# A change to a kernel

A Trainium2 kernel in Tile. Each change is traced through the code before it is run; then its result is given, and at the end why.

## The kernel

This version passes the check below. Parts that the changes do not touch are left out, as marked.

~~~python
from contextlib import ExitStack
from itertools import chain
import concourse.bass as bass
import concourse.tile as tile
from concourse import mybir
from concourse.masks import make_identity
from concourse._compat import with_exitstack
F32 = mybir.dt.float32
I32 = mybir.dt.int32
BF16 = mybir.dt.bfloat16
AF = mybir.ActivationFunctionType
ALU = mybir.AluOpType
# ... lines 13 to 15 left out
P = 128
B = 4
S = 128
NG = 4
NK = 9
NL = NK * NG
# ... lines 22 to 24 left out
PADW = S + 2
# ... lines 26 to 28 left out
NQ = 4
DQ = P // NQ
WCAT = 4 * P + P
RY, RX = 3, 4
SY, SX = RY + 2, RX + 2
# ... lines 34 to 39 left out
NYB = S // RY + 1
# ... lines 41 to 44 left out
OW = PADW + 2
# ... lines 46 to 92 left out
    nc.vector.tensor_copy(wide[:, 1], d.unsqueeze(2).to_broadcast([P, NGN, GS]))
    col = psum.tile([P, 2], F32, name="gn_ps2", tag="gn_ps")
    for i in range(2):
        nc.tensor.matmul(
            col[:, i : i + 1], lhsT=wide[:, i].rearrange("p g r -> p (g r)"),
            rhs=c.mean[:, 0:1], start=True, stop=True,
        )
    mvp = work.tile([P, 2], F32, name="gf_mvp")
    nc.vector.tensor_copy(mvp, col)
    return scale_shift(nc, c, keep, mvp[:, 0:1], mvp[:, 1:2], tag)
def gn_part(nc, c, work, keep, psum, stats, tag, at="gn_ps"):
    mv = stats
    mean_ps = psum.tile([P, 1], F32, name="gn_ps3", tag=at)
    nc.tensor.matmul(mean_ps, lhsT=c.gmean, rhs=mv[:, 0:1], start=True, stop=True)
    mean = keep.tile([P, 1], F32, name=f"m_{tag}")
    nc.vector.tensor_copy(mean, mean_ps)
    d = work.tile([P, 1], F32, name="gp_d")
    nc.vector.tensor_tensor(d, mv[:, 0:1], mean, ALU.subtract)
    nc.vector.tensor_tensor(d, d, d, ALU.mult)
    nc.vector.tensor_tensor(d, d, mv[:, 1:2], ALU.add)
    var_ps = psum.tile([P, 1], F32, name="gn_ps4", tag=at)
    nc.tensor.matmul(var_ps, lhsT=c.gmean, rhs=d, start=True, stop=True)
    var = work.tile([P, 1], F32, name="gp_var")
    nc.vector.tensor_copy(var, var_ps)
    return (mean, *scale_shift(nc, c, keep, mean, var, tag))
def gn_steps(nc, c, work, keep, psum, stats, tag, got):
    n = stats.shape[2]
    mv = work.tile([P, NGN, 2], F32, name="gf_mv")
    for g in range(NGN):
        nc.vector.bn_aggr(mv[:, g, :], stats[:, g, :, :].rearrange("p n s -> p (n s)", n=n))
        if g % 8 == 7:
            yield
    mean_bc = psum.tile([P, NGN], F32, name="gn_ps", tag="gn_ps")
    mcol = work.tile([P, NGN], F32, name="gf_mcol")
    nc.vector.tensor_copy(mcol, mv[:, :, 0])
    yield
    nc.tensor.matmul(mean_bc, lhsT=c.mean, rhs=mcol, start=True, stop=True)
    yield
    d = work.tile([P, NGN], F32, name="gf_d")
    nc.vector.tensor_tensor(d, mcol, mean_bc, ALU.subtract)
    nc.vector.tensor_tensor(d, d, d, ALU.mult)
    nc.vector.tensor_tensor(d, d, mv[:, :, 1], ALU.add)
    wide = work.tile([P, 2, NGN, GS], F32, name="gf_wide")
    nc.vector.tensor_copy(wide[:, 0], mcol.unsqueeze(2).to_broadcast([P, NGN, GS]))
    nc.vector.tensor_copy(wide[:, 1], d.unsqueeze(2).to_broadcast([P, NGN, GS]))
    yield
    col = psum.tile([P, 2], F32, name="gn_ps2", tag="gn_ps")
    for i in range(2):
        nc.tensor.matmul(
            col[:, i : i + 1], lhsT=wide[:, i].rearrange("p g r -> p (g r)"),
            rhs=c.mean[:, 0:1], start=True, stop=True,
        )
    yield
    mvp = work.tile([P, 2], F32, name="gf_mvp")
    nc.vector.tensor_copy(mvp, col)
    yield
    got.extend(scale_shift(nc, c, keep, mvp[:, 0:1], mvp[:, 1:2], tag))
    yield
def deform_layer(tc, c, small, x, w_off, b_off, w_def, x1, tabs, offs, offys):
    nc = tc.nc
    RC = 16
    RO = 4
    LOAD_STEPS = 3
    with ExitStack() as ctx:
        wp = ctx.enter_context(tc.tile_pool(name="l0w", bufs=1))
        ps_g = ctx.enter_context(tc.tile_pool(name="l0ps_g", bufs=1, space=PSUM))
        ps_t = ctx.enter_context(tc.tile_pool(name="l0ps_t", bufs=1, space=PSUM))
        ps_v = ctx.enter_context(tc.tile_pool(name="l0ps_v", bufs=2, space=PSUM))
        ps_c = ctx.enter_context(tc.tile_pool(name="l0ps_c", bufs=1, space=PSUM))
        NPY, NPX = RY + 1, RX
        NPH = NPY + NPX
        KS = 3
        keep = ctx.enter_context(tc.tile_pool(name="l0keep", bufs=2))
        one = ctx.enter_context(tc.tile_pool(name="l0one", bufs=1))
        two = ctx.enter_context(tc.tile_pool(name="l0two", bufs=2))
        three = ctx.enter_context(tc.tile_pool(name="l0three", bufs=3))
        woff = wp.tile([P, 2 * NL], F32, name="woff")
        boff = wp.tile([2 * NL, 1], F32, name="boff")
        wdef = wp.tile([P, NK, P], F32, name="wdef")
        wsum = wp.tile([2 * NL, 1], F32, name="wsum")
# ... lines 173 to 179 stand in the diff
        pixels = [wp.tile([P, NXB + 1, CG], F32, name=f"pixels_{i}") for i in range(3)]
        parts = wp.tile([2 * NL, NPART, RO * OW], BF16, name="parts")
        def rims():
            zero = two.tile([P, 2 * SX * P], F32, name="zero", tag="x1c")
            nc.vector.memset(zero, 0.0)
            zoff = zero[0 : 2 * NL - NLY, 0 : NPART * OW].bitcast(BF16)
            zoff = zoff.rearrange("p (n l) -> p n l", n=NPART)
            row = (NXB + 1) * CG
            for b in range(B):
                for ch, r0, n in ((0, CH - 2, 2), (S // CH + 1, 0, 1)):
                    for g in range(NG):
                        nc.scalar.dma_start(
                            tabs[b][ch, g, r0 : r0 + n].rearrange("r s x c -> (r s) (x c)"),
                            zero[0 : n * SX, 0:row],
                        )
                for xb, s0, s1 in ((0, 0, 2), (NXB, 2, SX)):
                    for sx in range(s0, s1):
                        nc.scalar.dma_start(
                            tabs[b][1 : S // CH + 1, :, :, sx, xb, :].rearrange(
                                "h g r c -> (h g r) c"
                            ),
                            zero[0:S, 0:P].rearrange("p (i c) -> p i c", c=CG),
                        )
                rows_ = offs[b].rearrange("(p n) l -> p n l", n=NPART)
                nc.scalar.dma_start(rows_[:, :, 0 : 2 * OW], zoff)
                nc.scalar.dma_start(rows_[:, :, (S + 2) * OW :], zoff)
                for r0 in (0, S + 2):
                    nc.scalar.dma_start(
                        offys[b][:, r0 : r0 + 2].rearrange("p r k c -> p (r k c)"),
                        zero[0 : 2 * NG, 0 : 2 * KS * OW],
                    )
        def tables():
            def lanes(t):
                return t.rearrange("p (g s) -> p g s", s=LG)[:, :, 0:NS].rearrange(
                    "p g (y x) -> p g y x", x=SX
                )
            downi = one.tile([1, RY, LANES], I32, name="downi", tag="rows")
            nc.gpsimd.memset(downi, 0)
            for i in range(RY):
                nc.gpsimd.iota(
                    lanes(downi[:, i]), pattern=[[0, NG], [-1, SY], [0, SX]], base=1 + i,
                    channel_multiplier=0,
                )
            down = one.tile([1, RY, LANES], F32, name="down", tag="rest")
            nc.gpsimd.tensor_copy(down, downi)
            awayi = two.tile([NG, NPH, LANES], I32, name="awayi", tag="x1c")
            nc.gpsimd.memset(awayi, 64)
            for i in range(NPY):
                nc.gpsimd.iota(
                    lanes(awayi[:, i]), pattern=[[0, NG], [1, SY], [0, SX]], base=-1 - i,
                    channel_multiplier=0,
                )
            for i in range(NPX):
                nc.gpsimd.iota(
                    lanes(awayi[:, NPY + i]), pattern=[[0, NG], [0, SY], [1, SX]], base=-1 - i,
                    channel_multiplier=0,
                )
            away = two.tile([NG, NPH, LANES], F32, name="away", tag="x1c")
            nc.gpsimd.tensor_copy(away, awayi)
            nc.gpsimd.affine_select(
                out=away, in_=away, pattern=[[0, NPH], [1, LANES]], compare_op=ALU.is_ge,
                fill=64.0, base=0, channel_multiplier=-LG,
            )
            nc.gpsimd.affine_select(
                out=away, in_=away, pattern=[[0, NPH], [-1, LANES]], compare_op=ALU.is_ge,
                fill=64.0, base=NS - 1, channel_multiplier=LG,
            )
            picks = one.tile([NG, 3, 4, 32], F32, name="picks", tag="rows")
            for i, sign in enumerate((1.0, -1.0, -1.0)):
                nc.gpsimd.memset(picks[:, i], sign)
            for i in range(2):
                first = 1 + NSPLIT * i
                nc.gpsimd.affine_select(
                    out=picks[:, i], in_=picks[:, i], pattern=[[0, 4], [1, 32]],
                    compare_op=ALU.is_ge, fill=0.0, base=-first, channel_multiplier=-NPART,
                )
                nc.gpsimd.affine_select(
                    out=picks[:, i], in_=picks[:, i], pattern=[[0, 4], [-1, 32]],
                    compare_op=ALU.is_ge, fill=0.0, base=first + NSPLIT - 1,
                    channel_multiplier=NPART,
                )
            nc.gpsimd.affine_select(
                out=picks[:, 2], in_=picks[:, 2], pattern=[[0, 4], [-1, 32]],
                compare_op=ALU.is_ge, fill=0.0, base=0, channel_multiplier=0,
            )
            for t in (*places, last):
                nc.gpsimd.memset(t, 1.0)
            for t in (wide, parts):
                nc.gpsimd.memset(t, 0.0)
            yield
            lane_ps = ps_g.tile([LANES, RY], F32, name="lane_ps", tag="gn_ps")
            for i in range(RY):
                nc.tensor.matmul(
                    lane_ps[:, i : i + 1], lhsT=down[:, i], rhs=c.ones[0:1, 0:1],
                    start=True, stop=True,
                )
            nc.vector.tensor_copy(lane_y, lane_ps)
            picks16 = one.tile([NG, 3, P], BF16, name="picks16", tag="ve")
            nc.vector.tensor_copy(picks16, picks.rearrange("g k q r -> g k (q r)"))
            kinds = three.tile([NG, 3, NPH * LANES], BF16, name="kinds", tag="v")
            flat = away.rearrange("g i l -> g (i l)")
            nc.vector.tensor_scalar(kinds[:, 2], flat, 0.0, None, ALU.is_equal)
            nc.vector.scalar_tensor_tensor(
                kinds[:, 0], flat, -1.0, kinds[:, 2], ALU.is_equal, ALU.subtract
            )
            nc.vector.scalar_tensor_tensor(
                kinds[:, 1], flat, 1.0, kinds[:, 0], ALU.is_equal, ALU.add
            )
            nc.vector.tensor_tensor(kinds[:, 1], kinds[:, 1], kinds[:, 2], ALU.subtract)
            to = spread.rearrange("p i l -> p (i l)")
            n = NPH * LANES // 2
            tp = ps_t.tile([P, KS + 1, 512], F32, name="t_ps")
            for h in range(2):
                at = slice(h * n, (h + 1) * n)
                for i in range(3):
                    nc.tensor.matmul(
                        tp[:, h, 0:n], lhsT=picks16[:, i], rhs=kinds[:, i, at],
                        start=i == 0, stop=i == 2,
                    )
                nc.scalar.copy(to[:, at], tp[:, h, 0:n])
            wsum_ps = ps_g.tile([2 * NL, 1], F32, name="wsum_ps", tag="gn_ps")
            nc.tensor.matmul(wsum_ps, lhsT=woff, rhs=c.ones[:, 0:1], start=True, stop=True)
            nc.vector.tensor_copy(wsum, wsum_ps)
            yield
        scales = {}
        def counted(b, dense):
            stats = one.tile([P, NGN, S // RC, 6], F32, name="stats0")
            for r in range(S // RC):
                if dense:
                    xc = three.tile([P, RC, S], F32, name="xc", tag="v")
                else:
                    xc = one.tile([P, RC, S], F32, name="xin")
                nc.sync.dma_start(xc, x[b, :, r * RC : (r + 1) * RC, :])
                for _ in range(1 if dense else LOAD_STEPS):
                    yield
                for g in range(NGN):
                    nc.vector.bn_stats(stats[:, g, r, :], xc[:, :, g * GS : (g + 1) * GS])
                    if g % 8 == 7:
                        yield
            if not dense:
                look_ahead(b)
            got = []
            yield from gn_steps(nc, c, one, keep, ps_g, stats, "x", got)
            _, s, t = got
            across = ps_g.tile([2 * NL, 2, P], F32, name="st_ps", tag="gn_ps")
            for i, v in enumerate((s, t)):
                diag = one.tile([P, P], F32, name=f"diag_{i}")
                nc.vector.tensor_scalar(diag, c.ident, v, None, ALU.mult)
                nc.tensor.matmul(
                    across[:, i], lhsT=c.ones[:, 0 : 2 * NL], rhs=diag, start=True, stop=True
                )
            yield
            st = keep.tile([2 * NL, 2, P], F32, name="st")
            nc.vector.tensor_copy(st, across)
            koff = keep.tile([2 * NL, S], F32, name="koff")
            nc.vector.tensor_scalar(koff, st[:, 1], wsum, boff, ALU.mult, ALU.add)
            scales[b] = (s, t, st, koff)
            yield
        def prepared(b, y0):
# ... lines 339 to 345 stand in the diff
                    rows = one.tile([P, NG, CH, CG], F32, name="rows")
                pt = ps_g.tile([P, RO, P], F32, name="img_ps", tag="gn_ps")
                for i in range(RO):
                    nc.tensor.transpose(pt[:, i], xc[:, h + i, :], c.ident)
                yield
                h0 = h % (2 * RO)
                nc.scalar.activation(
                    rows[:, :, h0 : h0 + RO], pt.rearrange("p r (g c) -> p g r c", g=NG),
                    AF.Identity, bias=t, scale=s,
                )
                if h0:
                    ch = (y0 + h) // CH + 1
                    for q in range(RX):
                        src = rows[q:S:RX].rearrange("x g r c -> x (g r) c")
                        for sx, x0 in ((q + 2, 0), (q - 2, 1)):
                            if sx >= 0:
                                nc.sync.dma_start(
                                    table[ch, :, :, sx, x0 : x0 + NXB, :].rearrange(
                                        "g r x c -> x (g r) c"
# ... lines 365 to 370 stand in the diff
                if h + RO == RC:
                    look_ahead(b)
                yield
                off = wide[:, :, 2 : S + 2]
                nc.vector.tensor_tensor(
                    off, po, st[:, 0].unsqueeze(1).to_broadcast([2 * NL, RO, S]), ALU.mult
                )
                nc.gpsimd.tensor_tensor(
                    off, off, koff.unsqueeze(1).to_broadcast([2 * NL, RO, S]), ALU.add
                )
                yield
                n = (b * S + y0 + h) // RO
                def to(i):
                    return parts[:, i].rearrange("p (r c) -> p r c", c=OW)[:, :, 2 : S + 2]
                def high(t, c0):
                    halves = t.rearrange("p r c -> p (r c)").bitcast(BF16)
                    halves = halves.rearrange("p (r c two) -> p r c two", r=RO, two=2)
                    return halves[:, :, c0 : c0 + S, 1]
                rest = one.tile([2 * NL, RO, S], F32, name="rest")
                nc.scalar.copy(to(0), high(wide, 2))
                nc.gpsimd.tensor_tensor(rest, off, high(wide, 2), ALU.subtract)
                r0 = y0 + h + 2
                for kx in range(KS):
                    nc.sync.dma_start(
                        offys[b][:, r0 : r0 + RO, kx, :],
                        wide[2 * NG * kx : 2 * NG * (kx + 1), :, 2 - kx : 2 - kx + OW],
                    )
                nc.vector.tensor_reduce(ranges[:, 0, n : n + 1], off, AX.XY, ALU.max)
                yield
                nc.vector.tensor_reduce(ranges[:, 1, n : n + 1], off, AX.XY, ALU.min)
                nc.scalar.copy(to(1), high(rest, 0))
                nc.gpsimd.tensor_tensor(to(2), rest, high(rest, 0), ALU.subtract)
                yield
                nc.vector.tensor_scalar(
                    parts[:, NSPLIT:], parts[:, 0:NSPLIT], 0.0, None, ALU.max
                )
                nc.sync.dma_start(
                    offs[b].rearrange("(p n) l -> p n l", n=NPART)[:, :, r0 * OW : (r0 + RO) * OW],
                    parts[NLY:],
                )
                ready[b] = y0 + h + RO
                yield
                yield
        WIDE = (S + 4) * OW
        X0 = (2 * NL - NLY - NL) * NPART
        def shifted(b, first, ky, row, count):
            whole = offs[b]
            return bass.AP(
                whole.tensor, whole.offset + first * WIDE + (row - ky + 2) * OW + 2,
                [[WIDE, NG * NPART], [NG * NPART * WIDE - 1, KS], [1, count]],
            )
        def same_on_lanes(b, g, row):
            whole = offys[b]
            return bass.AP(
                whole.tensor,
                whole.offset + (g * (S + 4) + row + 2) * KS * OW,
# ... lines 427 to 433 stand in the diff
                nc.sync.dma_start(
                    y[q * LG : (q + 1) * LG, 0 : KS - 1].rearrange("p i r k c -> p i (r k c)"),
                    same_on_lanes(b, q, RY * j),
                )
                nc.sync.dma_start(
                    t[32 * q + 1 : 32 * q + KROWS].rearrange("p k r c -> p k (r c)"),
                    shifted(b, first, ky, RY * j, RY * OW),
                )
            if j + 1 == NYB:
                for q in (KS - 1, KS):
                    first, ky = from_[q]
                    nc.sync.dma_start(
                        last[32 * q + 1 : 32 * q + KROWS].rearrange("p k r c -> p k (r c)"),
                        shifted(b, first, ky, PADW - 1, OW),
                    )
            return t
        def load_pixels(b, j):
            t = pixels[(b * NYB + j) % 3]
            p = 0
            while p < SY:
                ch, r = divmod(CH - 2 + RY * j + p, CH)
                n = min(SY - p, CH - r)
                for g in range(NG):
                    l0 = g * LG + p * SX
                    nc.sync.dma_start(
                        t[l0 : l0 + n * SX].rearrange("l x c -> l (x c)"),
                        tabs[b][ch, g, r : r + n].rearrange("r s x c -> (r s) (x c)"),
                    )
                p += n
            return t
        def spread_offsets(src, rows, taps):
            tp = ps_t.tile([P, KS + 1, 512], F32, name="t_ps")
            ph0 = 0 if rows == RY else RY
            for i in range(NPX):
                cs = slice(i, OW, RX)
                for q in (*taps, KS):
                    at = slice(32 * q, 32 * q + KROWS)
                    to = tp[0:LANES, q, 0 : rows * OW].rearrange("p (r c) -> p r c", c=OW)
                    if q < KS:
                        nc.tensor.matmul(
                            to[:, :, cs], lhsT=spread[at, NPY + i, :], rhs=src[at, :, cs],
                            start=True, stop=True,
                        )
                    elif i < rows:
                        nc.tensor.matmul(
                            to[:, i], lhsT=spread[at, ph0 + i, :], rhs=src[at, i],
                            start=True, stop=True,
                        )
            return tp
        def across(n, r):
            t = tent[n % 4][:, 0 : KS - 1, r].rearrange("p k x c -> p k (x c)")
            nc.scalar.activation(t, t, AF.Abs, bias=lane_y[:, r : r + 1])
        def lowered(n):
            t = tent[n % 4][:, 0 : KS - 1]
            nc.vector.tensor_scalar(t, t, 1.0, 0.0, ALU.subtract, ALU.min)
        def tents(tp, m, loaded, rows):
            n = rows * OW
            ty = two.tile([LANES, RY * OW], F32, name="ty")
            nc.scalar.copy(ty[:, 0:n], tp[0:LANES, KS, 0:n])
            tx = tp[0:LANES, 0:KS, 0:n].rearrange("p k (r c) -> p k r c", c=OW)
            if loaded is not None:
                nc.vector.tensor_tensor(loaded, loaded, tx[:, 0 : KS - 1], ALU.mult)
            nc.vector.tensor_tensor(
                m, ty[:, 0:n].rearrange("p (r c) -> p r c", c=OW), tx[:, KS - 1], ALU.mult
            )
        def sample(m, pix, i, rows):
            n = rows * RX
            vp = ps_v.tile([P, 4 * n + 2 * rows], F32, name="v_ps")
            for h in range(5 if i + 1 == NG_X else 4):
                xb = 4 * i + h
                w = RX if xb < NXB else 2
                for g in range(NG):
                    at = slice(g * LG, g * LG + NS)
                    nc.tensor.matmul(
                        vp[g * CG : (g + 1) * CG, h * n : h * n + rows * w].rearrange(
                            "p (k c) -> p k c", c=w
                        ),
                        lhsT=pix[at, xb, :], rhs=m[at, :, RX * xb : RX * xb + w],
                        start=True, stop=True,
                    )
# ... lines 514 to 540 left out
                    to_count.extend(
                        (stats[:, g, y // RC - 1, :], chunk[b][:, :, g * GS : (g + 1) * GS])
                        for g in range(NGN)
                    )
                    nc.sync.dma_start(x1[b, :, y - RC : y, :], chunk[b])
        def count(n):
            for _ in range(min(n, len(to_count))):
                nc.vector.bn_stats(*to_count.pop(0))
        def convolved(b, y0, y1, terms, stats, first, each):
            n = y1 - y0
            xr = one.tile([P, RY, S], F32, name="xres")
            nc.sync.dma_start(xr[:, 0:n], x[b, :, y0:y1, :])
            pc = ps_c.tile([P, RY, S], F32, name="conv_ps")
            todo = [(term, kx) for term in terms for kx in range(3)]
            for m, ((ky, at, v, k0, r0, r1), kx) in enumerate(todo):
                if m >= first and (m - first) % each == 0:
                    yield
                nc.tensor.matmul(
                    pc[:, at : at + r1 - r0, :], lhsT=wdef[:, 3 * ky + kx, :],
                    rhs=v[:, k0 // KS, r0:r1, kx, kx : kx + S],
                    start=m == 0, stop=m + 1 == len(todo),
                )
            yield
            finish(b, y0, y1, pc, xr, stats)
        def terms_of(j, before, now):
            if j == 0:
                return 0, 1, [(2, 0, now, 6, 2, 3), (1, 0, now, 3, 1, 2), (0, 0, now, 0, 0, 1)]
            return RY * j - 2, RY * j + 1, [
                (0, 0, before, 0, 1, 3), (1, 0, before, 3, 2, 3),
                (0, 2, now, 0, 0, 1), (2, 0, now, 6, 0, 3), (1, 1, now, 3, 0, 2),
            ]
        blocks = [(b, j) for b in range(B) for j in range(NYB)]
        norms = [None] * B
        ready = [0] * B
        given = [0] * B
        beside = {"now": None, "ahead": None, "norms": [], "count": 1, "row": (0, 0)}
        def x1_norm(b, stats):
            got = []
            yield from gn_steps(nc, c, one, small, ps_g, stats, f"x1_{b}", got)
            norms[b] = got[1:]
        def next_job():
            b, row = beside["row"]
            nb = next((i for i in range(b, B) if given[i] < S), B)
            lead = (nb - b) * S + (given[nb] if nb < B else 0) - row
            if beside["count"] <= min(nb, B - 1) or (lead > 20 and beside["count"] == b + 1 < B):
                beside["count"] += 1
                return counted(beside["count"] - 1, False)
            if nb < B:
                given[nb] += RC
                return prepared(nb, given[nb] - RC)
            return None
        def look_ahead(b):
            job = next_job()
            if job is not None:
                next(job)
            beside["ahead"] = job
        def step(b, row):
            beside["row"] = (b, row)
            if beside["now"] is None:
                if beside["norms"]:
                    beside["now"] = beside["norms"].pop(0)
                else:
                    beside["now"] = beside["ahead"] or next_job()
                    beside["ahead"] = None
                if beside["now"] is None:
                    return False
            try:
                next(beside["now"])
            except StopIteration:
                beside["now"] = None
            return True
        def need(b, row):
            while ready[b] <= min(row, S - 1):
                step(b, row)
        rows_in = {}
        def spread_row(n, kx):
            return spread_offsets(rows_in[n][:, kx], RY, range(KS))
        def multiply(n, kx, tp):
            t = tent[n % 4][:, :, :, kx]
            tents(tp, t[:, KS - 1], t[:, 0 : KS - 1], RY)
        def load_row(n):
            if n < len(blocks):
                b, j = blocks[n]
                need(b, RY * j + 2)
                rows_in[n] = load_places(b, j)
        order = {getattr(mybir.EngineType, e) for e in ("PE", "Activation", "DVE", "Pool", "SP")}
        ctx.enter_context(tc.manual_schedule(engines=order))
        nc.scalar.dma_start(woff[:, NLY:], w_off[:, NLY:])
        nc.scalar.dma_start(boff[NLY:], b_off[:, NLY:].rearrange("o n -> n o"))
        for kx in range(KS):
            at = slice(2 * NG * kx, 2 * NG * (kx + 1))
            nc.scalar.dma_start(
                woff[:, at].rearrange("p (i g) -> p i g", g=NG),
                w_off[:, 0:NLY].rearrange("p (i k g) -> p i k g", k=KS, g=NG)[:, :, kx],
            )
            nc.scalar.dma_start(
                boff[at],
                b_off[:, 0:NLY].rearrange("o (i k g) -> i k g o", k=KS, g=NG)[:, kx],
            )
        nc.scalar.dma_start(wdef, w_def)
        beside["now"] = next_job()
        building = tables()
        next(building)
        rims()
        for i, _ in enumerate(counted(0, True)):
            if i == 5:
# ... lines 647 to 664 stand in the diff
            end = j + 1 == NYB
            if end:
                me = one.tile([LANES, KS, 1, OW], F32, name="me")
# ... lines 668 to 677 stand in the diff
                    keep_samples(*vps)
                if i % 2 == 0:
# ... lines 680 to 697 stand in the diff
            if j == 0:
                if b:
                    count(len(to_count))
                    beside["norms"].append(x1_norm(b - 1, stats))
                stats = two.tile([P, NGN, S // RC, 6], F32, name="stats1")
            if not end:
                convs = convolved(b, *terms_of(j, before, v), stats, 3, 2)
            else:
                keep_samples(*vps)
                vps = None
                ve = one.tile([P, 1, 1, KS, PADW], F32, name="ve")
                vek = ve.rearrange("p k r x c -> p (k r x) c")
                for i in range(NG_X):
                    keep_samples(sample(me[:, :, 0], pix, i, KS), vek, i, KS)
                convs = chain(
                    convolved(b, *terms_of(j, before, v), stats, 6, 3),
                    convolved(
                        b, S - 1, S,
                        [(2, 0, ve, 0, 0, 1), (1, 0, v, 3, 2, 3), (0, 0, v, 0, 1, 2)], stats, 3, 6,
                    ),
                )
            before = v
        ends = wp.tile([2 * NL, 2], F32, name="ends")
        nc.vector.tensor_reduce(ends[:, 0:1], ranges[:, 0], AX.X, ALU.max)
        nc.vector.tensor_reduce(ends[:, 1:2], ranges[:, 1], AX.X, ALU.min)
        most = wp.tile([2 * NL, 1], F32, name="most")
        nc.vector.scalar_tensor_tensor(most, ends[:, 1:2], -1.0, ends[:, 0:1], ALU.mult, ALU.max)
        for _ in convs:
            pass
        most_ps = ps_g.tile([1, 2 * NL], F32, name="most_ps", tag="gn_ps")
        nc.tensor.matmul(
            most_ps, lhsT=most, rhs=c.ident[0 : 2 * NL, 0 : 2 * NL], start=True, stop=True
        )
        row = wp.tile([1, 1], F32, name="most_row")
        nc.vector.tensor_reduce(row, most_ps, AX.X, ALU.max)
        nc.vector.tensor_scalar(row, row, 1.0, None, ALU.is_gt)
        far = small.tile([1, 1], I32, name="far")
        nc.vector.tensor_copy(far, row)
        count(len(to_count))
        beside["norms"].append(x1_norm(B - 1, stats))
        while step(B, S):
            pass
        return norms, far
def deform_general(tc, c, norms, x, w_off, b_off, w_def, x1, imgs):
    nc = tc.nc
    RC = 16
    RB = 4
    YB = 8
    with ExitStack() as ctx:
        wp = ctx.enter_context(tc.tile_pool(name="l0w", bufs=1))
        keep = ctx.enter_context(tc.tile_pool(name="l0keep", bufs=2))
        one = ctx.enter_context(tc.tile_pool(name="l0one", bufs=1))
        two = ctx.enter_context(tc.tile_pool(name="l0two", bufs=2))
        three = ctx.enter_context(tc.tile_pool(name="l0three", bufs=3))
        ps_g = ctx.enter_context(tc.tile_pool(name="l0ps_g", bufs=1, space=PSUM))
        ps_i = ctx.enter_context(tc.tile_pool(name="l0ps_i", bufs=1, space=PSUM))
        ps_o = ctx.enter_context(tc.tile_pool(name="l0ps_o", bufs=1, space=PSUM))
        ps_t = ctx.enter_context(tc.tile_pool(name="l0ps_t", bufs=3, space=PSUM))
        ps_c = ctx.enter_context(tc.tile_pool(name="l0ps_c", bufs=2, space=PSUM))
        woff = wp.tile([P, 2 * NL], F32, name="woff")
        nc.scalar.dma_start(woff, w_off)
        wdef = wp.tile([P, NK, P], F32, name="wdef")
        nc.scalar.dma_start(wdef, w_def)
        base = wp.tile([P, 2, 3, 3, NG], F32, name="base")
        basei = wp.tile([P, 2, 3, 3, NG], I32, name="basei")
        nc.gpsimd.iota(
            basei[:, 0], pattern=[[1, 3], [0, 3], [0, NG]], base=0, channel_multiplier=0
        )
        nc.gpsimd.iota(
            basei[:, 1], pattern=[[0, 3], [1, 3], [0, NG]], base=0, channel_multiplier=1
        )
        nc.vector.tensor_copy(base, basei)
        base = base.rearrange("p d i j g -> p (d i j g)")
        boff = wp.tile([P, 2 * NL], F32, name="boff")
        nc.scalar.dma_start(boff, b_off.partition_broadcast(P))
        nc.vector.tensor_tensor(base, base, boff, ALU.add)
        rowi = wp.tile([P, S], I32, name="rowi")
        nc.gpsimd.iota(rowi, pattern=[[1, S]], base=0, channel_multiplier=0)
        row = wp.tile([P, S], F32, name="row")
        nc.vector.tensor_copy(row, rowi)
        groupi = wp.tile([P, NK, NG], I32, name="groupi")
# ... lines 779 to 781 left out
        group = wp.tile([P, NK, NG], F32, name="group")
# ... lines 783 to 786 left out
        wsum = wp.tile([P, 2 * NL], F32, name="wsum")
        nc.vector.tensor_copy(wsum, wsum_ps)
        rim = wp.tile([104, 5, 3 * 2 * CG], F32, name="rim")
# ... lines 790 to 794 left out
        def norm_and_table(b):
            stats = one.tile([P, NGN, S // RC, 6], F32, name="stats0")
            for r in range(S // RC):
# ... lines 798 to 801 left out
                yield
            _, s, t = gn_free(nc, c, one, keep, ps_g, stats, "x")
# ... lines 804 to 806 left out
            yield
# ... lines 808 to 817 left out
            for y0 in range(0, S, YB):
# ... lines 819 to 843 left out
                yield
            put(now, S, 2)
            yield
# ... lines 847 to 886 left out
        for _ in norm_and_table(0):
            pass
        for b in range(B):
# ... lines 890 to 943 left out
            for _ in ahead:
# ... lines 945 to 949 left out
def scan_layer(tc, c, small, x1, w, norms, x2T, later):
# ... lines 951 to 959 left out
    with ExitStack() as ctx:
        wp = ctx.enter_context(tc.tile_pool(name="l1w", bufs=1))
# ... lines 962 to 967 left out
        stats = wp.tile([P, 2, B, CH, 6], F32, name="stats2")
        parts_of = wp.tile([P, B, NCH, 2], F32, name="parts2")
        wt = wp.tile([P, TAPS, P], F32, name="wconv")
        nc.scalar.dma_start(wt, w.rearrange("k i o -> i k o"))
        taps = wt.rearrange("i (a r) o -> i r a o", r=PHASES)
        less2 = wp.tile([P, PHASES, P], F32, name="less2")
# ... lines 974 to 977 left out
        ):
            both[name] = wp.tile([P, PHASES, P], F32, name=name)
            nc.vector.tensor_tensor(both[name], one, other, ALU.add)
        both["w012"] = wp.tile([P, PHASES, P], F32, name="w012")
        nc.vector.tensor_tensor(both["w012"], both["w01"], taps[:, 2], ALU.add)
        add, less = ALU.add, ALU.subtract
        carry = [wp.tile([P, 2 * PHASES, B, WP], F32, name=f"carry_{i}") for i in range(2)]
# ... lines 985 to 1019 left out
        def count(n):
            for _ in range(min(n, len(to_count))):
# ... lines 1022 to 1038 left out
        ready = {0: (px, scaled(px))}
        for y in range(S):
# ... lines 1041 to 1045 left out
            px, rt = ready.pop(y)
# ... lines 1047 to 1062 left out
            if y + 1 < S:
                pn = turned(y + 1)
                ready[y + 1] = (pn, scaled(pn))
# ... lines 1066 to 1128 left out
        away = wp.tile([P, B, NCH], F32, name="away2")
# ... lines 1130 to 1137 left out
def weave(*parts):
    done = [0] * len(parts)
    out = []
    for _ in range(sum(map(len, parts))):
# ... lines 1142 to 1148 left out
def last_weights(tc, c, pool, w2, w3):
# ... lines 1150 to 1164 left out
    def load(prep):
# ... lines 1166 to 1171 left out
        blocks = w.raw[:, 0 : WCAT - P].rearrange("p (q n e) -> p q n e", q=NQ, n=4)
        bblocks = w.braw[:, 0 : WCAT - P].rearrange("p (q n e) -> p q n e", q=NQ, n=4)
        both = ((left_w, left_b), (right_w, right_b), (lgate_w, lgate_b), (rgate_w, rgate_b))
        for n, (wgt, bias) in enumerate(both):
            nc.scalar.dma_start(blocks[:, :, n, :], wgt.rearrange("p (q e) -> p q e", q=NQ))
# ... lines 1177 to 1200 left out
def message_and_triangle(tc, c, x2T, x3d, gates, counted, w, out):
# ... lines 1202 to 1212 left out
    with ExitStack() as ctx:
        wp = ctx.enter_context(tc.tile_pool(name="l3w", bufs=1))
# ... lines 1215 to 1217 left out
        one = ctx.enter_context(tc.tile_pool(name="l3one", bufs=1))
# ... lines 1219 to 1224 left out
        ps_g = ctx.enter_context(tc.tile_pool(name="l3ps_g", bufs=2, space=PSUM))
# ... lines 1226 to 1254 left out
        normed = [wp.tile([P, JB, P], F32, name=f"normed_{i}") for i in range(2)]
# ... lines 1256 to 1258 left out
        def prelude(b):
# ... lines 1260 to 1274 left out
            def factors_of_x2():
                var = two.tile([P, 1], F32, name="gp_var")
                nc.vector.tensor_copy(var, v["ps"])
                _, v["s"], v["t"] = scale_shift(nc, c, two, v["mean"], var, "x2")
# ... lines 1279 to 1322 left out
        def sums_of(b):
# ... lines 1324 to 1359 left out
            def means():
                _, _, less, lessb, squares = got[b]
# ... lines 1362 to 1368 left out
            def variances():
                _, _, less, lessb, squares = got[b]
# ... lines 1371 to 1534 left out
        def given(b):
# ... lines 1536 to 1559 left out
            def turn(k):
                gt, _ = pend[k]
# ... lines 1562 to 1639 left out
def tile_preact_convs(ctx: ExitStack, tc: tile.TileContext, x, w_off, b_off, w_def, w_conv,
# ... lines 1641 to 1651 left out
    offs = [
        dram.tile([(2 * NL - NLY) * NPART, (S + 4) * OW], BF16, name=f"off_{b}") for b in range(B)
    ]
    offys = [dram.tile([2 * NG, S + 4, 3, OW], F32, name=f"offy_{b}") for b in range(B)]
# ... lines 1656 to 1702 left out
~~~

## The check

Each version is built for the chip and then run in the instruction-level simulator with its race detector on. The run must end, and the outputs must be finite and agree with the reference within bounds. A version can fail by a data race, a semaphore race, a deadlock, NaN or inf, wrong values, a read of memory that it has not written, or a refusal by the build. The simulator fills memory that was never written with NaN and refuses most reads of bytes that still belong to an earlier tile. Tile gives a tile its slot at its first write; tiles of one tag take their slots in the order in which the code first writes them, while other ready work may be reordered; a deadlock over slots is found when the kernel is built.

## Change 1, to the kernel above

~~~diff
--- before.py
+++ after.py
@@ -173,7 +173,7 @@
         ranges = wp.tile([2 * NL, 2, B * S // RO], F32, name="ranges")
         spread = wp.tile([P, NPH, LANES], BF16, name="spread")
         lane_y = wp.tile([LANES, RY], F32, name="lane_y")
-        places = [wp.tile([P, KS, RY, OW], BF16, name=f"places_{i}") for i in range(2)]
+        places = [wp.tile([P, KS, RY, OW], BF16, name=f"places_{i}") for i in range(3)]
         wide = wp.tile([2 * NL, RO, OW + 2], F32, name="offwide")
         tent = [wp.tile([LANES, KS, RY, KS, OW], F32, name=f"tent_{i}") for i in range(4)]
         last = wp.tile([P, 3, 1, OW], BF16, name="places_last")
@@ -339,7 +339,8 @@
             table = tabs[b]
             xc = one.tile([P, RC, S], F32, name="xin")
             nc.sync.dma_start(xc, x[b, :, y0 : y0 + RC, :])
-            yield
+            for _ in range(3):
+                yield
             s, t, st, koff = scales[b]
             for h in range(0, RC, RO):
                 if h % (2 * RO) == 0:
@@ -365,6 +366,7 @@
                                     ),
                                     src,
                                 )
+                yield
                 yield
                 po = ps_g.tile([2 * NL, RO, S], F32, name="off_ps", tag="gn_ps")
                 nc.tensor.matmul(po, lhsT=woff, rhs=xc[:, h : h + RO, :], start=True, stop=True)
@@ -427,7 +429,7 @@
                 [[0, LG], [(NG * (S + 4) - 1) * KS * OW, KS - 1], [1, RY * KS * OW]],
             )
         def load_places(b, j):
-            t = places[(b * NYB + j) % 2]
+            t = places[(b * NYB + j) % 3]
             y = tent[(b * NYB + j) % 4]
             from_ = [(X0 + KS * NG * NPART * ky, ky) for ky in range(KS)] + [(0, KS - 1)]
             for q, (first, ky) in enumerate(from_):
@@ -647,18 +649,17 @@
                 next(building)
             if i == 10:
                 next(beside["now"])
-        load_row(0)
-        load_row(1)
-        pixel_tiles = {0: load_pixels(*blocks[0])}
-        for r in range(RY):
-            across(0, r)
-        lowered(0)
+        for n in range(3):
+            load_row(n)
+        pixel_tiles = {n: load_pixels(*blocks[n]) for n in range(2)}
+        for n in range(2):
+            for r in range(RY):
+                across(n, r)
+            lowered(n)
         for kx in range(KS):
             multiply(0, kx, spread_row(0, kx))
         vps, before, convs, stats = None, None, iter(()), None
         for n, (b, j) in enumerate(blocks):
-            if n + 1 < len(blocks):
-                pixel_tiles[n + 1] = load_pixels(*blocks[n + 1])
             pix = pixel_tiles.pop(n)
             m = tent[n % 4].rearrange("p k r x c -> p (k r x) c")
             more = n + 1 < len(blocks)
@@ -668,10 +669,12 @@
             v = three.tile([P, KS, RY, KS, PADW], F32, name="v")
             vk = v.rearrange("p k r x c -> p (k r x) c")
             for i in range(NG_X):
-                if i == 1:
-                    load_row(n + 2)
-                kx = i // 2 - 1
-                batch = more and i in (2, 4, 6)
+                if i == 2:
+                    load_row(n + 3)
+                    if n + 2 < len(blocks):
+                        pixel_tiles[n + 2] = load_pixels(*blocks[n + 2])
+                kx = i // 2
+                batch = more and i in (0, 2, 4)
                 if batch:
                     tp = spread_row(n + 1, kx)
                 if vps is not None:
@@ -680,18 +683,17 @@
                     next(convs, None)
                     next(convs, None)
                 vps = sample(m, pix, i, NK * RY), vk, i, NK * RY
-                if more and i < 2:
-                    for r in range(i, 2 * i + 1):
-                        across(n + 1, r)
-                if more and i == 1:
-                    lowered(n + 1)
                 if batch:
                     multiply(n + 1, kx, tp)
+                if n + 2 < len(blocks) and i > 4:
+                    across(n + 2, i - 5)
+                    if i == 7:
+                        lowered(n + 2)
                 if end and i in (3, 5, 7):
                     kx = (i - 3) // 2
                     tents(spread_offsets(last[:, kx], 1, (KS - 1,)), me[:, kx], None, 1)
                 count(6)
-                for _ in range(2 if ready[b] < min(S, RY * j + 26) else 1):
+                for _ in range(2 if ready[b] < min(S, RY * j + 29) else 1):
                     step(b, RY * j + 2)
             for _ in convs:
                 pass
~~~

### Trace

1. The hunks, in order:
 - `places`: 2 tiles become 3.
 - `prepared`: three yields after the `xin` load, and one more yield before `po`.
 - `load_places`: the index becomes `% 3`.
 - Startup: rows 0..2 and pixels 0..1 are loaded; `across` and `lowered` run for blocks 0 and 1.
 - Main loop: the pixel load at the head is removed. `load_row(n + 3)` and pixels `n + 2` are issued at `i == 2`, the spread batch at i = 0, 2, 4, and `across`/`lowered` of `n + 2` at i = 5..7. The step threshold rises to `RY * j + 29`.

2. Does the third `places` tile get its constant row? `for t in (*places, last): nc.gpsimd.memset(t, 1.0)` covers every list entry, so row 32q is written. The growth is 3·3·132·2 = 2376 bytes per partition. Several sizes are left out, so the full total cannot be formed.

3. Rotation of `places`: in block n, `load_row(n + 3)` writes slot n % 3. `rows_in[n]` was consumed by `spread_row(n, kx)` in block n-1 at i = 0, 2, 4, and for n = 0 before the loop. Those reads come earlier in the traced order, and Tile tracks the WAR dependency.

4. Rotation of `tent`: block n samples n % 4, multiplies n+1, runs `across` on n+2 and loads n+3. That is four distinct tiles. The loaded one, (n+3) % 4, was last read by the samples of block n-1, all issued before block n starts. `lowered(n + 1)` ran at i = 7 of block n-1, ahead of `multiply(n + 1, 0, tp)`; for n = 0, startup does it.

5. Rotation of `pixels`: tile (n+2) % 3 was last read in block n-1, including the `me` samples of an end block. `pixel_tiles.pop(n)` finds 0 and 1 from startup and later keys from two blocks earlier.

6. PSUM: `l0ps_t` has one buffer. A batch's `spread_row` and `multiply` fall in one trip at even i. The end-block `tents(spread_offsets(last...` runs at i = 3, 5, 7. The two never overlap. In `gn_ps`, only one `beside["now"]` job advances at a time, and `look_ahead` advances the next job only to its load. The extra yield lies between `pt`'s last read and `po`'s first write, so the single slot is free in turn.

7. Are table rows written before `load_pixels(n + 2)`? Pixels of block j+2 reach image row 3j+8. Table rows are stored in groups of 8 at `if h0:`, three steps after `ready` becomes 8k+4. In block 0, ready = 12 and row 8 is needed. Trips i = 0 and i = 1 take two steps each, so four steps have run, and the third emits the table store for rows 8..15. In a middle block the previous `need` left ready at 3j+9 or more. If that was 8k, row 3j+8 is already stored; if it was 8k+4, at least eight steps have followed. This closes for the table.

8. Are the offsets written before `load_places`? The guard is `need(b, RY * j + 2)`, which asks only for ready ≥ 3j+3. The read in `shifted` starts at `(row - ky + 2) * OW + 2` and takes `RY * OW` contiguous elements per (row, kx), with kx moving the start back by one. For ky = 0 and kx = 0 it ends two elements into the padded row after the last guarded row, that is, columns 0 and 1 of image row 3j+3. For kx = 1 it takes one such element. When ready equals 3j+3 exactly, has that row been stored?

9. Startup by hand: `load_row(0)` needs row 2, so ready = 4; its overrun is in image row 3, stored. `load_row(1)` needs row 5, so ready = 8; its overrun is in row 6, stored. `load_row(2)` needs row 8, so ready = 12; its overrun is in row 9, stored. The generator is then suspended at the first yield after `ready[b] = y0 + h + RO` with h = 8.

10. Block 0: the trips i = 0 and 1 give four steps, since 12 < 29.
 - Step one reaches the second trailing yield.
 - Step two does the h = 12 transposes.
 - Step three does the activation and table stores.
 - Step four reaches the added yield.
 The `po` matmul and the `offs` store for h = 12 are not emitted, and ready is still 12.

11. At i == 2, `load_row(3)` calls `need(0, 11)`. The test `12 <= 11` is false, so no step runs. `load_places(0, 3)` has row = 9. For ky = 0, kx = 0 the start is 11·132 + 2 = 1454 with count 396, so the last element is 1849. Padded row 14 begins at 1848.

12. Who wrote padded row 14? `rims` writes padded rows 0, 1 and from S+2 on. The store with `r0 = y0 + h + 2` has covered rows 2..13 through h = 8. Row 14 belongs to h = 12, whose store comes later in the traced order, so the dependency can only make that store wait for this read. Elements 1848 and 1849 are unwritten DRAM, on every schedule.

13. Could an earlier writer close it? Each `offs[b]` is its own DRAM tile, and the printed lines show only these two writers. Before the change, `load_row(3)` came in block 1 at i = 1. After ready = 12 at i = 1 of block 0 came fourteen steps in that block and two in block 1, while eight reach ready = 16. Row 12 was stored then, so the exposure is new.

14. Do the bytes matter? They land in `places` columns 130 and 131 of the third row. `spread_offsets` uses all columns (`slice(i, OW, RX)`), so, unless a read of them is refused first, these elements go through the matmul to `tp` and through `loaded * tx` into `tent`. `sample` stops at column 129 (the last xb takes w = 2), so outputs would likely stay finite. The failure is therefore the unwritten read itself, or NaN seen on the way, rather than wrong values.

15. Weighing: slots, banks and table rows close. The unwritten read at `load_places(0, 3)` is certain and is met first in block 0. The forecast is a read of never-written memory, with NaN on the way as the next likeliest label. A pass is possible only if such a read of unused columns goes unnoticed.

Verdict before the run: it reads memory that it has not written, or goes out of bounds (chance of passing: 27 in 100).

### Result

The version produced NaN or inf.

~~~text
NonfiniteError: off_0_86 has 72 nan elements, 0.25252525252525254%
~~~

## Trying a fix

Steps 11 and 12 found this. off_0_86 is likely `offs[0]`; 0.2525% makes 72 of 28512 = 24 * 3 * 396 elements, so 24 partitions. There kx = 0 overruns by two elements and kx = 1 by one: 24 * 3 = 72.

~~~diff
--- before.py
+++ after.py
@@ -624,5 +624,5 @@
             if n < len(blocks):
                 b, j = blocks[n]
-                need(b, RY * j + 2)
+                need(b, RY * j + RY)
                 rows_in[n] = load_places(b, j)
         order = {getattr(mybir.EngineType, e) for e in ("PE", "Activation", "DVE", "Pool", "SP")}
~~~

The guard now asks for image row 3j+3: `load_row(3)` steps on to ready = 16, so padded row 14 is stored. The clamp to S - 1 leaves the last rows to `rims`. It also backs the pixel load, whose rows to 3j+8 lie in a stored group. No space is added; extra steps run while no `t_ps` is held. A later fault hidden by this early stop remains the main risk. Chance of passing: 84 in 100.

The patched version passed the check.

The run confirms that asking for one row more removes the unwritten read and that the check finds no second fault behind it; the patched version was not run on a chip. The patch cures the fault and keeps every hunk of the change. It gives up a little pacing: in block 0 the remaining steps run inside `load_row(3)`. `load_pixels` still has no guard of its own and relies on the `load_row` before it.

## Why change 1 failed

Each element that a load reads has to be written by a write that the code issues earlier; where a progress guard alone is to ensure this, it has to cover the last flat element that the access pattern reads. `need(b, RY * j + 2)` stops one row short of that, and the passing kernel has the same guard: there pacing alone protected `load_row(3)`, since rows 12 to 15 were stored before block 1 loaded row block 3. The rule comes from the code and the check's NaN fill. On a chip the outputs would likely be unharmed (not run), since `sample` stops at column 129.

The trace in hindsight. The forecast was right about the fault: the never-written read was found, though the run reported it as NaN, the label that step 15 ranked second. Steps 8 to 12 decided it, and they hold.

The result settles step 15's doubt whether such a read is noticed, and leaves open step 14's guess that the outputs stay finite. Step 13 takes eight trips per block as given, though the line that sets `NG_X` is left out; the change's `across(n + 2, i - 5)` and `if i == 7:` fit that count.

To carry over. When a change moves a load nearer to its producer, compare the last flat element that the access pattern reads, overrun into the next row included, with what the progress guard promises and what other earlier writes, such as those of `rims`, have covered. A guard that is one row short can be hidden by pacing alone.
